# A change to a kernel

A Trainium2 kernel in Tile for eight cores. Each change is traced through the code before it is run; then its result is given, and at the end why.

## The inputs

From the reference program:

~~~python
kernel_name = 'mk_xattn_ffn_d1_seqx_r4_dd884b'
~~~

The reference program's inputs, by name, type and shape, before any split over the cores:

~~~text
x: bfloat16 [16, 100, 256]
ctx_1024: bfloat16 [16, 361, 256]
mask_Bx1x1xS2_ff1: bfloat16 [16, 1, 1, 361]
L0_xattn_wq: bfloat16 [256, 256]
L0_xattn_bq: bfloat16 [256]
L0_xattn_wk: bfloat16 [256, 256]
L0_xattn_bk: bfloat16 [256]
L0_xattn_wv: bfloat16 [256, 256]
L0_xattn_bv: bfloat16 [256]
L0_xattn_wo: bfloat16 [256, 256]
L0_xattn_bo: bfloat16 [256]
L0_ffn_norm_g: bfloat16 [256]
L0_ffn_norm_b: bfloat16 [256]
L0_ffn_slot_g: bfloat16 [256]
L0_ffn_slot_b: bfloat16 [256]
L0_ffn_scale: bfloat16 [1]
L0_ffn_slot_embeds: bfloat16 [16, 64, 256]
L0_ffn_Wg: bfloat16 [16, 256, 512]
L0_ffn_bg: bfloat16 [16, 512]
L0_ffn_Wu: bfloat16 [16, 256, 512]
L0_ffn_bu: bfloat16 [16, 512]
L0_ffn_Wd: bfloat16 [16, 512, 256]
L0_ffn_bd: bfloat16 [16, 256]
~~~

## The kernel

This version passes the check below.

~~~python
from concourse import mybir, bass
from concourse.masks import make_identity
from concourse.libnrt import (
    PhysicalAddress,
    get_dma_mask_from_physical,
    logical_to_physical_core_id,
)
BF = mybir.dt.bfloat16
F32 = mybir.dt.float32
I32 = mybir.dt.int32
ACT = mybir.ActivationFunctionType
ALU = mybir.AluOpType
AX = mybir.AxisListType
ENG = mybir.EngineType
CORES = ("core_a", "core_b", "hbm")
def input_shard_spec():
    return {
        "x": (CORES, None, None),
        "ctx_1024": (CORES, None, None),
        "mask_Bx1x1xS2_ff1": (CORES, None, None, None),
        "L0_ffn_slot_embeds": (CORES, None, None),
    }
B, N, D, S2, H, HD = 2, 100, 256, 361, 16, 16
E, SL, F = 16, 64, 512
KT = [(0, 128), (128, 128), (256, 105)]
EPS = 1e-5
LIM = 280.0
NW = 14
def kernel(tc, ins, outs):
    nc = tc.nc
    out = outs[0]
    x, ctx, mask = ins["x"], ins["ctx_1024"], ins["mask_Bx1x1xS2_ff1"]
    g = lambda n: ins["L0_" + n]
    with tc.sbuf_pool(name="cst", bufs=1) as cp, tc.sbuf_pool(name="rot", bufs=2) as rp:
        ident = cp.tile([128, 128], BF, name="ident")
        ones = cp.tile([128, 128], BF, name="ones")
        ones_row = ones[0:1, :]
        nhalf = cp.tile([128, 2], F32, name="nhalf")
        warm = cp.tile([1, 2], F32, name="warm")
        mrow = cp.tile([B, 384], BF, name="mrow")
        msel = cp.tile([B, B, N], BF, name="msel")
        x_sb = cp.tile([N, B, D], BF, name="x_sb")
        ctx_sb = cp.tile([128, B, 3, D], BF, name="ctx_sb")
        w_sb = {nm: cp.tile([128, 2, D], BF, name=nm + "_sb") for nm in ("wk", "wq", "wv", "wo")}
        se_sb = cp.tile([128, 1, D], BF, name="se_sb")
        rows = cp.tile([1, 2, D], BF, name="rows")
        vrow = cp.tile([10, 128], BF, name="vrow")
        sc_row = cp.tile([1, 1], BF, name="sc_row")
        brow = cp.tile([128, 128], BF, name="brow")
        row = lambda nm: g(nm)[:].rearrange("(o d) -> o d", o=1)
        def ld_w(nm):
            nc.sync.dma_start(out=w_sb[nm][:], in_=g("xattn_" + nm)[:, :].rearrange("(k p) d -> p k d", p=128))
        def ld_ctx(b):
            nc.sync.dma_start(out=ctx_sb[:, b, 0:2, :], in_=ctx[b, 0:256, :].rearrange("(t p) d -> p t d", p=128))
        ctx_ms = tc.manual_schedule(engines={ENG.PE, ENG.Activation, ENG.DVE, ENG.Pool, ENG.SP})
        ctx_ms.__enter__()
        make_identity(nc, ident[:])
        nc.vector.memset(ones[:], 1.0)
        nc.vector.memset(nhalf[:], -0.5)
        nc.vector.memset(mrow[:, S2:], 0.0)
        nc.sync.dma_start(out=x_sb[:], in_=x[:, :, :].rearrange("b n d -> n b d"))
        ld_ctx(0)
        nc.scalar.dma_start(out=ctx_sb[0:105, 0, 2, :], in_=ctx[0, 256:361, :])
        nc.scalar.activation(out=warm[:], in_=nhalf[0:1, 0:2], func=ACT.Exp)
        ld_w("wk")
        nc.gpsimd.dma_start(out=rows[:, 0, :], in_=row("xattn_bq"))
        nc.gpsimd.dma_start(out=mrow[:, 0:S2], in_=mask[:, 0, 0, :])
        ld_w("wq")
        ld_ctx(1)
        nc.sync.dma_start(out=ctx_sb[0:105, 1, 2, :], in_=ctx[1, 256:361, :])
        nc.sync.dma_start(out=se_sb[:, 0, :], in_=g("ffn_slot_embeds")[:, :, :].rearrange("e s d -> (e s) d"))
        ld_w("wv")
        ld_w("wo")
        vr = lambda i, nm: nc.gpsimd.dma_start(out=vrow[2 * i:2 * i + 2, :], in_=g(nm)[:].rearrange("(k p) -> k p", p=128))
        vr(0, "ffn_slot_g")
        vr(1, "ffn_slot_b")
        nc.gpsimd.dma_start(out=sc_row[:], in_=g("ffn_scale")[:].rearrange("(o d) -> o d", o=1))
        bo_row = cp.tile([1, D], BF, name="bo_row")
        def ld_late():
            vr(4, "xattn_bv")
            nc.gpsimd.dma_start(out=bo_row[:], in_=row("xattn_bo"))
            vr(2, "ffn_norm_g")
            vr(3, "ffn_norm_b")
            nc.gpsimd.memset(vaug[:, :, :, :, HD:HD + 1], 1.0)
            nc.gpsimd.dma_start(out=brow[0:64, :], in_=g("ffn_bg")[:, :].rearrange("e (c p) -> (e c) p", p=128))
            nc.gpsimd.dma_start(out=brow[64:128, :], in_=g("ffn_bu")[:, :].rearrange("e (c p) -> (e c) p", p=128))
            nc.gpsimd.dma_start(out=bd_sb[:], in_=g("ffn_bd")[:, :])
        bd_sb = cp.tile([16, D], BF, name="bd_sb")
        wg_sb, wu_sb, wd_sb = [], [], []
        def ld_experts():
            for e in range(E):
                t1 = cp.tile([128, 2, F], BF, tag="wg", bufs=NW, name="wg")
                t2 = cp.tile([128, 2, F], BF, tag="wu", bufs=NW, name="wu")
                t3 = cp.tile([128, 4, D], BF, tag="wd", bufs=NW, name="wd")
                if e == 0:
                    nc.gpsimd.memset(t1[:, 0, 0:1], 0.0)
                nc.sync.dma_start(out=t1[:], in_=g("ffn_Wg")[e].rearrange("(k p) f -> p k f", p=128))
                nc.sync.dma_start(out=t2[:], in_=g("ffn_Wu")[e].rearrange("(k p) f -> p k f", p=128))
                nc.sync.dma_start(out=t3[:], in_=g("ffn_Wd")[e].rearrange("(c p) o -> p c o", p=128))
                wg_sb.append(t1); wu_sb.append(t2); wd_sb.append(t3)
        hsel = cp.tile([128, 8], BF, name="hsel")
        hmask = cp.tile([128, 4], BF, name="hmask")
        xn = cp.tile([N, B, D], BF, name="xn")
        x1 = cp.tile([N, B, D], F32, name="x1")
        xnT = cp.tile([128, 2, B * N], BF, name="xnT")
        vcol = cp.tile([128, 10], F32, name="vcol")
        bvc = cp.tile([128, 2], BF, name="bvc")
        bcol = cp.tile([128, 128], F32, name="bcol")
        mb = cp.tile([128, B, 3], F32, name="mb")
        mbs = cp.tile([128, B, 3], F32, name="mbs")
        maxm = cp.tile([B, 1], F32, name="maxm")
        ctxT = cp.tile([128, B, 2, S2], BF, name="ctxT")
        KTt = cp.tile([128, B, 2, S2], BF, name="KTt")
        qbd = cp.tile([128, 2, B, 4, N], BF, name="qbd")
        vaug = cp.tile([128, B, 3, H, HD + 1], BF, name="vaug")
        se1 = cp.tile([128, 2, 128], BF, name="se1")
        seT = cp.tile([128, 8, 2, 128], BF, name="seT")
        PT = [cp.tile([128, 3, H * N], BF, name=f"pt{b}") for b in range(B)]
        on = cp.tile([N, B, D], BF, name="on")
        ot = cp.tile([128, B, 2, N], BF, name="ot")
        xn2 = cp.tile([N, B, D], BF, name="xn2")
        xhT = cp.tile([128, B, 2, N], BF, name="xhT")
        Ebn = cp.tile([N, B, E * SL], BF, name="Ebn")
        esum = cp.tile([N, B, E], BF, name="esum")
        esT = cp.tile([E, B, N], BF, name="esT")
        rs_ = cp.tile([N, B], F32, name="rs_")
        ET = cp.tile([128, B, 8, N], BF, name="ET")
        sT = cp.tile([128, 2, E, 128], BF, name="sT")
        every = cp.tile([N, 8, B * D], BF, name="every")
        def ln_stats_a(src, n, eps_a, eps_b, tag):
            P = src.shape[0]
            st = rp.tile([128, 2, 6], F32, name="st_" + tag, bufs=1)
            mv = rp.tile([128, 2, 2], F32, name="mv_" + tag, bufs=1)
            vv = rp.tile([128, 2], F32, name="vv_" + tag, bufs=1)
            for i in range(n):
                nc.vector.bn_stats(out=st[:P, i, :], in_=src[:, i, :])
                nc.vector.bn_aggr(out=mv[:P, i, :], in_=st[:P, i, :])
            nc.vector.tensor_scalar(out=vv[:P, :n], in0=mv[:P, :n, 1], scalar1=eps_a, scalar2=eps_b, op0=ALU.mult, op1=ALU.add)
            return mv, vv
        def ln_stats_b(vv, P, n, tag):
            rs = rp.tile([128, 2], F32, name="rs_" + tag, bufs=1)
            nc.gpsimd.tensor_tensor(out=rs[:P, :n], in0=vv[:P, :n], in1=nhalf[:P, :n], op=ALU.pow)
            return rs
        def ln_stats(src, n, eps_a, eps_b, tag):
            mv, vv = ln_stats_a(src, n, eps_a, eps_b, tag)
            return mv, ln_stats_b(vv, src.shape[0], n, tag)
        def ln_apply(eng, dst, src, mv, rs, i, P):
            eng.tensor_scalar(out=dst, in0=src, scalar1=mv[:P, i, 0:1], scalar2=rs[:P, i:i + 1], op0=ALU.subtract, op1=ALU.mult)
        sg = lambda k: vcol[:, 0 + k:1 + k]
        sb_ = lambda k: vcol[:, 2 + k:3 + k]
        ng = lambda k: vcol[:, 4 + k:5 + k]
        nb = lambda k: vcol[:, 6 + k:7 + k]
        class Gate:
            def __init__(self, b, p0, p1, accum=True):
                self.b, self.p0, self.n, self.accum = b, p0, p1 - p0, accum
            def logits(self, m):
                self.lt = lt = m[:, 0:self.n * N].rearrange("p (t n) -> p t n", t=self.n)
                for t in range(self.n):
                    for k in range(2):
                        nc.tensor.matmul(lt[:, t, :], seT[:, self.p0 + t, k, :], xhT[:, self.b, k, :], start=t == 0 and k == 0, stop=True, skip_group_check=True)
            def top(self):
                self.nmx = rp.tile([128, 4], BF, name="nmx", bufs=4)
                nc.vector.tensor_reduce(out=self.nmx[:, 0:self.n], in_=self.lt, axis=AX.X, op=ALU.max, negate=True)
            def shift(self):
                n = self.n
                nc.tensor.matmul(self.lt, ident[:], self.nmx[:, 0:n].rearrange("p (t o) -> p t o", o=1).broadcast_to([128, n, N]),
                                 start=False, stop=True, skip_group_check=True)
                self.DT = rp.tile([128, 4, N], BF, name="DT", bufs=5)
                self.cs = rp.tile([128, 4], F32, name="cs", bufs=5)
            def exp(self, t=None):
                if self.accum:
                    for t in range(self.n) if t is None else (t,):
                        nc.scalar.activation(out=self.DT[:, t, :], in_=self.lt[:, t, :], func=ACT.Exp, accum_out=self.cs[:, t:t + 1])
                else:
                    nc.scalar.activation(out=self.DT[:, 0:self.n, :], in_=self.lt, func=ACT.Exp)
            def norm(self):
                n = self.n
                DT, cs = self.DT[:, 0:n, :], self.cs[:, 0:n]
                if not self.accum:
                    nc.vector.tensor_reduce(out=cs, in_=DT, axis=AX.X, op=ALU.add)
                nc.vector.reciprocal(cs, cs)
                nc.vector.tensor_tensor(out=DT, in0=DT, in1=cs.rearrange("p (t o) -> p t o", o=1).broadcast_to([128, n, N]), op=ALU.mult)
            def flip(self, m, cpy):
                for t in range(self.n):
                    nc.tensor.transpose(m[:N, t * 128:(t + 1) * 128], self.DT[:, t, :], ident[:])
                self.Dn = rp.tile([N, 512], BF, name="Dn", bufs=5)
                cpy(self.Dn[:, 0:self.n * 128], m[:N, 0:self.n * 128])
            def slots(self, m, k, eng):
                b, w = self.b, self.n * 128
                nc.tensor.matmul(m[:, 0:w], xn2[:, b, k * 128:(k + 1) * 128], self.Dn[:, 0:w], start=True, stop=True)
                dst = sT[:, k, 2 * self.p0:2 * self.p0 + 2 * self.n, b * SL:(b + 1) * SL]
                src = m[:, 0:w].rearrange("p (e s) -> p e s", s=SL)
                if eng is nc.scalar:
                    nc.scalar.activation(out=dst, in_=src, func=ACT.Identity, bias=nb(k), scale=ng(k))
                else:
                    nc.vector.tensor_scalar(out=dst, in0=src, scalar1=ng(k), scalar2=nb(k), op0=ALU.mult, op1=ALU.add)
        class Combine:
            def __init__(self, b):
                self.b = b
                self.rmm = rp.tile([N, 1], F32, name="rmm")
            def logits(self, m):
                self.m = m
                for hf in range(2):
                    for k in range(2):
                        nc.tensor.matmul(m[:N, hf, :], xhT[:, self.b, k, :], seT[:, hf * 4:hf * 4 + 4, k, :], start=k == 0, stop=k == 1)
            def top(self):
                nc.vector.tensor_reduce(out=self.rmm[:], in_=self.m[:N, :, :], axis=AX.XY, op=ALU.max, negate=True)
            def exp(self):
                nc.scalar.activation(out=Ebn[:, self.b, :].rearrange("p (h c) -> p h c", h=2), in_=self.m[:N, :, :], func=ACT.Exp,
                                     bias=self.rmm[:], accum_out=rs_[:, self.b:self.b + 1])
            def flip(self, m, cpy):
                for p in range(8):
                    nc.tensor.transpose(m[:, p * N:(p + 1) * N], Ebn[:, self.b, p * 128:(p + 1) * 128], ident[:N, :N])
                cpy(ET[:, self.b, :, :], m[:, 0:8 * N].rearrange("p (e n) -> p e n", e=8))
            def expert_sums(self, hf):
                with nc.allow_low_precision("weights of the output bias"):
                    nc.vector.tensor_reduce(out=esum[:, self.b, hf * 8:hf * 8 + 8], in_=Ebn[:, self.b, hf * 512:(hf + 1) * 512].rearrange("p (e s) -> p e s", e=8), axis=AX.X, op=ALU.add)
        vcopy = lambda o, i: nc.vector.tensor_copy(o, i)
        acopy = lambda o, i: nc.scalar.copy(o, i)
        def av(b, o, hs):
            pt = PT[b]
            for h in hs:
                w = N if h % 8 == 7 else 128
                for t, (k0, kn) in enumerate(KT):
                    nc.tensor.matmul(o[:w, h * 17:(h + 1) * 17], pt[:kn, t, h * N:h * N + w], vaug[:kn, b, t, h, :], start=t == 0, stop=t == 2)
        def av_out(b, o):
            ov = o[:N, 0:H * 17].rearrange("p (h c) -> p h c", h=H)
            rz = rp.tile([N, H], F32, name="rz")
            nc.vector.reciprocal(rz[:], ov[:, :, 16])
            nc.vector.tensor_tensor(out=on[:, b, :].rearrange("p (h c) -> p h c", h=H), in0=ov[:, :, 0:HD],
                                    in1=rz[:].rearrange("p (h o) -> p h o", o=1).broadcast_to([N, H, HD]), op=ALU.mult)
        def wo_flip(b, m, cpy):
            mo = m[:].rearrange("p (k c) -> p k c", k=2)
            for k in range(2):
                nc.tensor.transpose(mo[:, k, 0:N], on[:, b, k * 128:(k + 1) * 128], ident[:N, :N])
            cpy(ot[:, b, :, :], mo[:, :, 0:N])
        def wo_mm(b, m):
            nc.tensor.matmul(m[:N, 0:D], ones_row[:, 0:N], rows[:, 1, :], start=True, stop=False)
            for k in range(2):
                nc.tensor.matmul(m[:N, 0:D], ot[:, b, k, :], w_sb["wo"][:, k, :], start=False, stop=k == 1)
            nc.vector.tensor_tensor(out=x1[:, b, :], in0=m[:N, 0:D], in1=x_sb[:, b, :], op=ALU.add)
        def ln2_stats(b):
            return ln_stats(x1[:, b:b + 1, :], 1, 1.0 + EPS, EPS * EPS, f"x1{b}")
        def ln2_apply(b, st):
            mv, rs = st
            ln_apply(nc.vector, xn2[:, b, :], x1[:, b, :], mv, rs, 0, N)
        def ln2_flip(b, m):
            for k in range(2):
                nc.tensor.transpose(m[:, k * 128:k * 128 + N], xn2[:, b, k * 128:(k + 1) * 128], ident[:N, :N])
            for k in range(2):
                nc.scalar.activation(out=xhT[:, b, k, :], in_=m[:, k * 128:k * 128 + N], func=ACT.Identity, bias=nb(k), scale=ng(k))
        with tc.psum_pool(name="psA", bufs=1) as pp:
            def m_tile(dt=F32):
                return pp.tile([128, 512] if dt == F32 else [128, 1024], dt, tag="m", bufs=4, name="m")
            def s_tile():
                return pp.tile([128, 2, 512], F32, tag="s", bufs=2, name="s")
            def ctx_flip(b):
                ms = [m_tile(BF), m_tile(BF)]
                for k in range(2):
                    for t, (k0, kn) in enumerate(KT):
                        nc.tensor.transpose(ms[k][:, k0:k0 + kn], ctx_sb[:kn, b, t, k * 128:(k + 1) * 128], ident[:kn, :kn])
                return ms
            def ctx_copy(b, ms, cpy):
                for k in range(2):
                    cpy[k](ctxT[:, b, k, :], ms[k][:, 0:S2])
            qmx = cp.tile([128, 2, B], F32, name="qmx")
            kmx = cp.tile([128, 2, B], F32, name="kmx")
            flag = [cp.tile([1, 1], I32, name=f"flag{b}") for b in range(B)]
            def k_mm(b, ms):
                for k in range(2):
                    for gg in range(2):
                        nc.tensor.matmul(ms[gg][:, 0:S2], w_sb["wk"][:, k, gg * 128:(gg + 1) * 128], ctxT[:, b, k, :], start=k == 0, stop=k == 1)
            def k_max(b, ms, gg):
                nc.vector.tensor_reduce(out=kmx[:, gg, b:b + 1], in_=ms[gg][:, 0:S2], axis=AX.X, op=ALU.max, apply_absolute_value=True)
            def k_out(b, ms, gg, cpy):
                cpy(KTt[:, b, gg, :], ms[gg][:, 0:S2])
            def q_mm(gg, m):
                for k in range(2):
                    nc.tensor.matmul(m[:, 0:B * N], w_sb["wq"][:, k, gg * 128:(gg + 1) * 128], xnT[:, k, :], start=k == 0, stop=False)
                nc.tensor.matmul(m[:, 0:B * N], rows[:, 0, gg * 128:(gg + 1) * 128], ones_row[:, 0:1].broadcast_to([1, B * N]), start=False, stop=True)
            def q_max(m, gg):
                nc.vector.tensor_reduce(out=qmx[:, gg, :], in_=m[:, 0:B * N].rearrange("p (b q) -> p b q", b=B), axis=AX.X, op=ALU.max, apply_absolute_value=True)
            qsb = cp.tile([128, 2, N], BF, name="qsb")
            def q_out(src, gg, b):
                nc.vector.tensor_tensor(
                    out=qbd[:, gg, b, :, :],
                    in0=src.rearrange("p (o q) -> p o q", o=1).broadcast_to([128, 4, N]),
                    in1=hmask[:].rearrange("p (j o) -> p j o", o=1).broadcast_to([128, 4, N]), op=ALU.mult)
            def guard_a(b):
                pr = rp.tile([128, 2, 8], BF, name="pr")
                kq = rp.tile([128, 2], F32, name="kq")
                nc.vector.tensor_tensor(out=kq[:], in0=kmx[:, :, b], in1=qmx[:, :, b], op=ALU.mult)
                nc.vector.tensor_tensor(out=pr[:], in0=hsel[:].rearrange("p (o h) -> p o h", o=1).broadcast_to([128, 2, 8]),
                                        in1=kq[:].rearrange("p (g o) -> p g o", o=1).broadcast_to([128, 2, 8]), op=ALU.mult)
                m = m_tile()
                nc.tensor.matmul(m[:, 0:16], ones[:], pr[:].rearrange("p g h -> p (g h)"), start=True, stop=True)
                return m
            def guard_b(b, m):
                bd = rp.tile([128, 1], F32, name="bd")
                nc.vector.tensor_reduce(out=bd[:], in_=m[:, 0:16], axis=AX.X, op=ALU.max)
                fl = rp.tile([128, 1], F32, name="fl")
                nc.vector.tensor_scalar(out=fl[:], in0=bd[:], scalar1=LIM, scalar2=-1e30, op0=ALU.is_gt, op1=ALU.mult)
                nc.vector.tensor_scalar(out=mbs[:, b, :], in0=mb[:, b, :], scalar1=fl[:], scalar2=None, op0=ALU.add)
                nc.vector.tensor_scalar(out=flag[b][:], in0=bd[0:1, :], scalar1=LIM, scalar2=None, op0=ALU.is_gt)
            def v_mm(b, t):
                k0, kn = KT[t]
                m = m_tile()
                for k in range(2):
                    nc.tensor.matmul(m[:kn, 0:D], ctxT[:, b, k, k0:k0 + kn], w_sb["wv"][:, k, :], start=k == 0, stop=k == 1)
                return m
            def v_proj(b, t, cpy):
                v_out(b, t, v_mm(b, t), cpy)
            def v_out(b, t, m, cpy):
                kn = KT[t][1]
                cpy(vaug[:kn, b, t, :, 0:HD], m[:kn, 0:D].rearrange("p (h c) -> p h c", h=H))
            S = {}
            def score(b, i):
                gg, t = i // 3, i % 3
                k0, kn = KT[t]
                s = S[b, i] = s_tile()
                for r in range(2):
                    nc.tensor.matmul(s[:kn, r, 0:4 * N], KTt[64 * r:64 * r + 64, b, gg, k0:k0 + kn],
                                     qbd[64 * r:64 * r + 64, gg, b, :, :], start=True, stop=True)
            def exp(b, i):
                gg, t = i // 3, i % 3
                kn = KT[t][1]
                nc.scalar.activation(
                    out=PT[b][:kn, t, gg * 8 * N:(gg + 1) * 8 * N].rearrange("p (r c) -> p r c", r=2),
                    in_=S.pop((b, i))[:kn, :, 0:4 * N], func=ACT.Exp, bias=mbs[:kn, b, t:t + 1], scale=0.25)
            def fallback(b):
                pt = PT[b]
                fv = nc.values_load(flag[b][0:1, 0:1], engines=[ENG.PE, ENG.Activation, ENG.DVE], skip_runtime_bounds_check_because="only compared with zero")
                with tc.If(fv != 0):
                    nm = rp.tile([N, H], BF, name="nm", bufs=1)
                    for h in range(H):
                        m = m_tile()
                        gg, r, j = h // 8, (h // 4) % 2, h % 4
                        nc.tensor.matmul(m[:N, 0:S2], qbd[64 * r:64 * r + 64, gg, b, j, :], KTt[64 * r:64 * r + 64, b, gg, :], start=True, stop=False)
                        nc.tensor.matmul(m[:N, 0:S2], msel[:, b, :], mrow[:, 0:S2], start=False, stop=True)
                        nc.vector.tensor_reduce(out=nm[:, h:h + 1], in_=m[:N, 0:S2], axis=AX.X, op=ALU.max, negate=True)
                    for gg in range(2):
                        dg = rp.tile([N, 8, N], BF, name="dg", bufs=1)
                        nc.vector.tensor_tensor(out=dg[:], in0=ident[:N, 0:N].rearrange("p (o q) -> p o q", o=1).broadcast_to([N, 8, N]),
                                                in1=nm[:, gg * 8:gg * 8 + 8].rearrange("p (h o) -> p h o", o=1).broadcast_to([N, 8, N]), op=ALU.mult)
                        for t, (k0, kn) in enumerate(KT):
                            for r in range(2):
                                m = m_tile()
                                nc.tensor.matmul(m[:kn, 0:4 * N], KTt[64 * r:64 * r + 64, b, gg, k0:k0 + kn],
                                                 qbd[64 * r:64 * r + 64, gg, b, :, :], start=True, stop=False)
                                nc.tensor.matmul(m[:kn, 0:4 * N], ones[:N, 0:kn], dg[:, 4 * r:4 * r + 4, :], start=False, stop=True)
                                c = (gg * 8 + r * 4) * N
                                nc.scalar.activation(out=pt[:kn, t, c:c + 4 * N], in_=m[:kn, 0:4 * N], func=ACT.Exp, bias=mb[:kn, b, t:t + 1], scale=0.25)
            def warm_up(n, m):
                for _ in range(n):
                    nc.tensor.matmul(m[:, 0:128], ones[:], ones[:], start=True, stop=True)
            sw = s_tile()
            warm_up(24, sw[:, 0, :])
            with nc.allow_low_precision("exact 0/1 sums"):
                nc.vector.tensor_reduce(out=hsel[:], in_=ident[:].rearrange("p (j c) -> p j c", j=8), axis=AX.X, op=ALU.add)
                nc.vector.tensor_tensor(out=hmask[:], in0=hsel[:, 0:4], in1=hsel[:, 4:8], op=ALU.add)
            nc.vector.tensor_copy(msel[:], ident[0:B, 0:B].rearrange("p (b o) -> p b o", o=1).broadcast_to([B, B, N]))
            mv, rs = ln_stats(x_sb, B, 1.0, EPS, "x")
            ld_late()
            ctx_copy(0, ctx_flip(0), [acopy, acopy])
            for b in range(B):
                ln_apply(nc.vector, xn[:, b, :], x_sb[:, b, :], mv, rs, b, N)
            m = m_tile(BF)
            mq = m[:].rearrange("p (k c) -> p k c", k=2)
            sk = s_tile()
            ks0 = [sk[:, 0, :], sk[:, 1, :]]
            k_mm(0, ks0)
            for b in range(B):
                for k in range(2):
                    nc.tensor.transpose(mq[:, k, b * N:(b + 1) * N], xn[:, b, k * 128:(k + 1) * 128], ident[:N, :N])
            acopy(xnT[:], mq[:, :, 0:B * N])
            nc.vector.tensor_reduce(out=maxm[:], in_=mrow[:, 0:S2], axis=AX.X, op=ALU.max)
            nc.vector.tensor_scalar(out=mrow[:, 0:S2], in0=mrow[:, 0:S2], scalar1=maxm[:], scalar2=4e9, op0=ALU.subtract, op1=ALU.mult)
            k_max(0, ks0, 0)
            k_max(0, ks0, 1)
            cm = ctx_flip(1)
            k_out(0, ks0, 0, acopy)
            k_out(0, ks0, 1, acopy)
            sq = s_tile()
            qs = [sq[:, 0, :], sq[:, 1, :]]
            for gg in range(2):
                q_mm(gg, qs[gg])
            q_max(qs[0], 0)
            q_max(qs[1], 1)
            vm = [v_mm(0, 0), v_mm(0, 1)]
            mg = guard_a(0)
            for t in range(3):
                nc.tensor.matmul(mg[:, 16 + 2 * t:18 + 2 * t], mrow[:, t * 128:(t + 1) * 128], ident[0:B, 0:B], start=True, stop=True)
            ctx_copy(1, cm, [acopy, acopy])
            for t in range(2):
                v_out(0, t, vm[t], acopy)
            vm = v_mm(0, 2)
            q_out(qs[0][:, 0:N], 0, 0)
            v_out(0, 2, vm, acopy)
            nc.vector.tensor_scalar(out=mb[:].rearrange("p b t -> p t b"), in0=mg[:, 16:22].rearrange("p (t b) -> p t b", b=B), scalar1=0.25, scalar2=None, op0=ALU.mult)
            guard_b(0, mg)
            score(0, 0)
            q_out(qs[1][:, 0:N], 1, 0)
            acopy(qsb[:], sq[:, :, N:2 * N])
            exp(0, 0)
            ks1 = [m_tile(), m_tile()]
            k_mm(1, ks1)
            score(0, 1)
            exp(0, 1)
            k_max(1, ks1, 0)
            k_max(1, ks1, 1)
            for gg in range(2):
                k_out(1, ks1, gg, vcopy)
            m = m_tile(BF)
            nc.tensor.transpose(m[:, 0:10], vrow[0:10, :], ident[:10, :10])
            ms = m_tile()
            nc.tensor.matmul(ms[:, 0:1], ones_row, sc_row[:], start=True, stop=True)
            score(0, 2)
            exp(0, 2)
            score(0, 3)
            exp(0, 3)
            mg = guard_a(1)
            smv, sst = ln_stats_a(se_sb, 1, 1.0, EPS, "se")
            vm = v_mm(1, 0)
            guard_b(1, mg)
            srs = ln_stats_b(sst, 128, 1, "se")
            q_out(qsb[:, 0, :], 0, 1)
            vcopy(vcol[:], m[:, 0:10])
            scl = rp.tile([128, 1], F32, name="scl", bufs=1)
            vcopy(scl[:], ms[:, 0:1])
            sen = rp.tile([128, D], BF, name="sen", bufs=1)
            ln_apply(nc.vector, sen[:], se_sb[:, 0, :], smv, srs, 0, 128)
            nc.vector.tensor_scalar(out=vcol[:, 0:4], in0=vcol[:, 0:4], scalar1=scl[:], scalar2=None, op0=ALU.mult)
            vcopy(bvc[:], vcol[:, 8:10])
            v_out(1, 0, vm, vcopy)
            score(0, 4)
            exp(0, 4)
            m = m_tile(BF)
            for k in range(2):
                nc.tensor.transpose(m[:, k * 128:(k + 1) * 128], sen[:, k * 128:(k + 1) * 128], ident[:])
            for k in range(2):
                nc.vector.tensor_scalar(out=se1[:, k, :], in0=m[:, k * 128:(k + 1) * 128], scalar1=sg(k), scalar2=sb_(k), op0=ALU.mult, op1=ALU.add)
            with tc.collective(replica_groups=[list(range(8))], shared_outs=[seT[:]], sems=1) as cc:
                (recv,) = cc.sems
                cc.remote_dma_broadcast_einops(seT[:].rearrange("p r k c -> p r (k c)"), se1[:].rearrange("p k c -> p (k c)"), remote_sem=recv, repeat="R p f -> S p R f")
                cc.wait_inc(recv, 16, acquire=[seT[:]])
            ld_experts()
            score(0, 5)
            exp(0, 5)
            q_out(qsb[:, 1, :], 1, 1)
            fallback(0)
            score(1, 0)
            exp(1, 0)
            v_proj(1, 1, vcopy)
            score(1, 1)
            exp(1, 1)
            v_proj(1, 2, vcopy)
            score(1, 2)
            exp(1, 2)
            o = m_tile()
            av(0, o, range(0, 4))
            score(1, 3)
            exp(1, 3)
            av(0, o, range(4, 8))
            score(1, 4)
            exp(1, 4)
            av(0, o, range(8, 14))
            score(1, 5)
            exp(1, 5)
            av(0, o, range(14, 16))
            av_out(0, o)
            m = m_tile()
            for k in range(2):
                nc.tensor.matmul(m[0:1, 0:D], bvc[:, k:k + 1], w_sb["wo"][:, k, :], start=k == 0, stop=k == 1)
            nc.vector.tensor_tensor(out=rows[:, 1, :], in0=m[0:1, 0:D], in1=bo_row[:], op=ALU.add)
            wo_flip(0, m_tile(BF), vcopy)
            fallback(1)
        G0a, G0b = Gate(0, 0, 4), Gate(0, 4, 8, False)
        G1a, G1b, G1c = Gate(1, 0, 2), Gate(1, 2, 4, False), Gate(1, 4, 8, False)
        C = [Combine(b) for b in range(B)]
        with tc.psum_pool(name="psB", bufs=1, reuse_waits="tile") as pp:
            def m_tile(dt=F32):
                return pp.tile([128, 512] if dt == F32 else [128, 1024], dt, tag="m", bufs=6, name="m2")
            def y_tile():
                return pp.tile([128, 2, 512], F32, tag="y", bufs=1, name="y")
            o = m_tile()
            wo_mm(0, m_tile())
            st0 = ln2_stats(0)
            av(1, o, range(0, 16))
            m = m_tile(BF)
            nc.tensor.transpose(m[:, 0:128], brow[:], ident[:])
            ln2_apply(0, st0)
            av_out(1, o)
            ln2_flip(0, m_tile(BF))
            wo_flip(1, m_tile(BF), vcopy)
            vcopy(bcol[:], m[:, 0:128])
            C[0].logits(y_tile())
            C[0].top()
            wo_mm(1, m_tile())
            G0a.logits(m_tile())
            st1 = ln2_stats(1)
            G0a.top()
            C[0].exp()
            G0a.shift()
            G0a.exp(0)
            G0a.exp(1)
            G0b.logits(m_tile())
            ln2_apply(1, st1)
            ln2_flip(1, m_tile(BF))
            G0a.exp(2)
            G0a.exp(3)
            G0b.top()
            G1a.logits(m_tile())
            G1a.top()
            C[1].logits(y_tile())
            G1a.shift()
            G1a.exp()
            G0a.norm()
            G0b.shift()
            G0b.exp()
            G1a.norm()
            C[1].top()
            G0a.flip(m_tile(BF), acopy)
            G1b.logits(m_tile())
            G1c.logits(m_tile())
            G1a.flip(m_tile(BF), vcopy)
            G1b.top()
            G1c.top()
            C[1].exp()
            G0a.slots(m_tile(), 0, nc.scalar)
            G0a.slots(m_tile(), 1, nc.scalar)
            G1a.slots(m_tile(), 0, nc.vector)
            G1a.slots(m_tile(), 1, nc.vector)
            G1b.shift()
            G1b.exp()
            G1c.shift()
            G1c.exp()
            y = y_tile()
            ga, hT, eo = {}, {}, {}
            def gate_up(e):
                pg = m_tile()
                pu = m_tile()
                for c in range(4):
                    for k in range(2):
                        nc.tensor.matmul(pg[:, c * 128:(c + 1) * 128], wg_sb[e][:, k, c * 128:(c + 1) * 128], sT[:, k, e, :], start=k == 0, stop=k == 1)
                for c in range(4):
                    for k in range(2):
                        nc.tensor.matmul(pu[:, c * 128:(c + 1) * 128], wu_sb[e][:, k, c * 128:(c + 1) * 128], sT[:, k, e, :], start=k == 0, stop=k == 1)
                ga[e] = rp.tile([128, 4, 128], BF, name="ga", bufs=3)
                hT[e] = rp.tile([128, 4, 128], BF, name="hT", bufs=3)
                for c in range(4):
                    nc.scalar.activation(out=ga[e][:, c, :], in_=pg[:, c * 128:(c + 1) * 128], func=ACT.Gelu, bias=bcol[:, e * 4 + c:e * 4 + c + 1])
                for c in range(4):
                    nc.vector.scalar_tensor_tensor(out=hT[e][:, c, :], in0=pu[:, c * 128:(c + 1) * 128], scalar=bcol[:, 64 + e * 4 + c:64 + e * 4 + c + 1],
                                                   in1=ga[e][:, c, :], op0=ALU.add, op1=ALU.mult)
            def down(e):
                po = m_tile()
                for c in range(4):
                    nc.tensor.matmul(po[:, 0:D], hT[e][:, c, :], wd_sb[e][:, c, :], start=c == 0, stop=c == 3)
                if e % 2 == 0:
                    eo[e // 2] = rp.tile([128, B, D], BF, name="eo", bufs=2)
                r = 64 * (e % 2)
                acopy(eo[e // 2][r:r + 64, 0, :], po[0:64, 0:D])
                vcopy(eo[e // 2][r:r + 64, 1, :], po[64:128, 0:D])
            def combine(p):
                for b in range(B):
                    nc.tensor.matmul(y[:N, b, 0:D], ET[:, b, p, :], eo[p][:, b, :], start=p == 0, stop=False)
            for i in range(E + 1):
                if i < E:
                    gate_up(i)
                if i >= 1:
                    down(i - 1)
                if i == 0:
                    G1b.norm()
                    G0b.norm()
                if i == 1:
                    G1b.flip(m_tile(BF), vcopy)
                    C[0].flip(m_tile(BF), acopy)
                if i == 2:
                    G1b.slots(m_tile(), 0, nc.vector)
                    G1b.slots(m_tile(), 1, nc.scalar)
                    C[1].flip(m_tile(BF), vcopy)
                if i == 3:
                    G0b.flip(m_tile(BF), acopy)
                    G1c.norm()
                if i == 4:
                    G1c.flip(m_tile(BF), acopy)
                    G0b.slots(m_tile(), 0, nc.vector)
                if i == 5:
                    G0b.slots(m_tile(), 1, nc.scalar)
                    G1c.slots(m_tile(), 0, nc.vector)
                if i == 6:
                    G1c.slots(m_tile(), 1, nc.scalar)
                if i == 7:
                    nc.gpsimd.memset(every[:], 0.0)
                if 7 <= i < 11:
                    C[(i + 1) % 2].expert_sums((i - 7) // 2)
                if i == 11:
                    m = m_tile(BF)
                    for b in range(B):
                        nc.tensor.transpose(m[:E, b * N:(b + 1) * N], esum[:, b, :], ident[:N, :N])
                    vcopy(esT[:], m[:E, 0:B * N].rearrange("p (b n) -> p b n", b=B))
                if i >= 4 and i % 2 == 0:
                    combine(i // 2 - 2)
                if i == 13:
                    for b in range(B):
                        nc.tensor.matmul(y[:N, b, 0:D], esT[:, b, :], bd_sb[:], start=False, stop=False)
            for b in range(B):
                nc.tensor.matmul(y[:N, b, 0:D], ET[:, b, 7, :], eo[7][:, b, :], start=False, stop=True)
            ctx_ms.__exit__(None, None, None)
            mine = cp.tile([N, B, D], BF, name="mine")
            ry = cp.tile([N, B], F32, name="ry")
            nc.vector.reciprocal(ry[:], rs_[:])
            for b in range(B):
                nc.vector.scalar_tensor_tensor(out=mine[:, b, :], in0=y[:N, b, 0:D], scalar=ry[:, b:b + 1], in1=x1[:, b, :], op0=ALU.mult, op1=ALU.add)
        ov = out[:, :, :].rearrange("(r b) n d -> n r b d", b=B)
        with tc.collective(replica_groups=[list(range(8))], shared_outs=[every[:]], sems=1) as cc:
            (recv,) = cc.sems
            for arm in tc.SwitchCoreId([ENG.Pool], n=256):
                rank = arm.logical % 8
                base = arm.logical - rank
                phys = [logical_to_physical_core_id(base + r, arm.node_id_4) for r in range(8)]
                masks = [get_dma_mask_from_physical(p, phys[0]) for p in phys]
                if rank:
                    pa = PhysicalAddress.from_phys(phys[0])
                    cc.remote_dma(every[:, rank, :], mine[:].rearrange("p b d -> p (b d)"), remote_sem=recv,
                                  pid=pa.pnc, routing_id=pa.rid, dma_engine_mask=masks[rank])
                else:
                    cc.wait_entry_barrier(synchronizes=[every[:]])
                    cc.wait_inc(recv, sum(bin(m).count("1") for m in masks[1:]), acquire=[every[:]])
        nc.sync.dma_start(out=ov[:, 0, :, :], in_=mine[:])
        nc.sync.dma_start(out=ov[:, 1:8, :, :], in_=every[:, 1:8, :].rearrange("p r (b d) -> p r b d", b=B))
~~~

## The check

Each version is built for the chip and then run in the instruction-level simulator with its race detector on. The run must end, and the outputs must be finite and agree with the reference within bounds. A version can fail by a data race, a semaphore race, a deadlock, NaN or inf, wrong values, a read of memory that it has not written, or a refusal by the build. The simulator fills memory that was never written with NaN and refuses most reads of bytes that still belong to an earlier tile. Tile gives a tile its slot at its first write; tiles of one tag take their slots in the order in which the code first writes them, while other ready work may be reordered; a deadlock over slots is found when the kernel is built.

## Change 1, to the kernel above

~~~diff
--- before.py
+++ after.py
@@ -238,6 +238,7 @@
             nc.tensor.matmul(m[:N, 0:D], ones_row[:, 0:N], rows[:, 1, :], start=True, stop=False)
             for k in range(2):
                 nc.tensor.matmul(m[:N, 0:D], ot[:, b, k, :], w_sb["wo"][:, k, :], start=False, stop=k == 1)
+        def wo_add(b, m):
             nc.vector.tensor_tensor(out=x1[:, b, :], in0=m[:N, 0:D], in1=x_sb[:, b, :], op=ALU.add)
         def ln2_stats(b):
             return ln_stats(x1[:, b:b + 1, :], 1, 1.0 + EPS, EPS * EPS, f"x1{b}")
@@ -251,7 +252,8 @@
                 nc.scalar.activation(out=xhT[:, b, k, :], in_=m[:, k * 128:k * 128 + N], func=ACT.Identity, bias=nb(k), scale=ng(k))
         with tc.psum_pool(name="psA", bufs=1) as pp:
             def m_tile(dt=F32):
-                return pp.tile([128, 512] if dt == F32 else [128, 1024], dt, tag="m", bufs=4, name="m")
+                return pp.tile([128, 512] if dt == F32 else [128, 1024], dt, tag="m", bufs=3, name="m")
+            ws = pp.tile([128, 512], F32, tag="w", bufs=1, name="ws")
             def s_tile():
                 return pp.tile([128, 2, 512], F32, tag="s", bufs=2, name="s")
             def ctx_flip(b):
@@ -286,13 +288,13 @@
                     out=qbd[:, gg, b, :, :],
                     in0=src.rearrange("p (o q) -> p o q", o=1).broadcast_to([128, 4, N]),
                     in1=hmask[:].rearrange("p (j o) -> p j o", o=1).broadcast_to([128, 4, N]), op=ALU.mult)
-            def guard_a(b):
+            def guard_a(b, m=None):
                 pr = rp.tile([128, 2, 8], BF, name="pr")
                 kq = rp.tile([128, 2], F32, name="kq")
                 nc.vector.tensor_tensor(out=kq[:], in0=kmx[:, :, b], in1=qmx[:, :, b], op=ALU.mult)
                 nc.vector.tensor_tensor(out=pr[:], in0=hsel[:].rearrange("p (o h) -> p o h", o=1).broadcast_to([128, 2, 8]),
                                         in1=kq[:].rearrange("p (g o) -> p g o", o=1).broadcast_to([128, 2, 8]), op=ALU.mult)
-                m = m_tile()
+                m = m_tile() if m is None else m
                 nc.tensor.matmul(m[:, 0:16], ones[:], pr[:].rearrange("p g h -> p (g h)"), start=True, stop=True)
                 return m
             def guard_b(b, m):
@@ -302,17 +304,13 @@
                 nc.vector.tensor_scalar(out=fl[:], in0=bd[:], scalar1=LIM, scalar2=-1e30, op0=ALU.is_gt, op1=ALU.mult)
                 nc.vector.tensor_scalar(out=mbs[:, b, :], in0=mb[:, b, :], scalar1=fl[:], scalar2=None, op0=ALU.add)
                 nc.vector.tensor_scalar(out=flag[b][:], in0=bd[0:1, :], scalar1=LIM, scalar2=None, op0=ALU.is_gt)
-            def v_mm(b, t):
+            def v_mm(b, t, m):
                 k0, kn = KT[t]
-                m = m_tile()
                 for k in range(2):
-                    nc.tensor.matmul(m[:kn, 0:D], ctxT[:, b, k, k0:k0 + kn], w_sb["wv"][:, k, :], start=k == 0, stop=k == 1)
-                return m
-            def v_proj(b, t, cpy):
-                v_out(b, t, v_mm(b, t), cpy)
+                    nc.tensor.matmul(m[:kn, :], ctxT[:, b, k, k0:k0 + kn], w_sb["wv"][:, k, :], start=k == 0, stop=k == 1)
             def v_out(b, t, m, cpy):
                 kn = KT[t][1]
-                cpy(vaug[:kn, b, t, :, 0:HD], m[:kn, 0:D].rearrange("p (h c) -> p h c", h=H))
+                cpy(vaug[:kn, b, t, :, 0:HD], m[:kn, :].rearrange("p (h c) -> p h c", h=H))
             S = {}
             def score(b, i):
                 gg, t = i // 3, i % 3
@@ -350,11 +348,10 @@
                                 nc.tensor.matmul(m[:kn, 0:4 * N], ones[:N, 0:kn], dg[:, 4 * r:4 * r + 4, :], start=False, stop=True)
                                 c = (gg * 8 + r * 4) * N
                                 nc.scalar.activation(out=pt[:kn, t, c:c + 4 * N], in_=m[:kn, 0:4 * N], func=ACT.Exp, bias=mb[:kn, b, t:t + 1], scale=0.25)
-            def warm_up(n, m):
+            def warm_up(n):
                 for _ in range(n):
-                    nc.tensor.matmul(m[:, 0:128], ones[:], ones[:], start=True, stop=True)
-            sw = s_tile()
-            warm_up(24, sw[:, 0, :])
+                    nc.tensor.matmul(ws[:, 0:128], ones[:], ones[:], start=True, stop=True)
+            warm_up(24)
             with nc.allow_low_precision("exact 0/1 sums"):
                 nc.vector.tensor_reduce(out=hsel[:], in_=ident[:].rearrange("p (j c) -> p j c", j=8), axis=AX.X, op=ALU.add)
                 nc.vector.tensor_tensor(out=hmask[:], in0=hsel[:, 0:4], in1=hsel[:, 4:8], op=ALU.add)
@@ -386,54 +383,64 @@
                 q_mm(gg, qs[gg])
             q_max(qs[0], 0)
             q_max(qs[1], 1)
-            vm = [v_mm(0, 0), v_mm(0, 1)]
+            v1, v2 = m_tile(), m_tile()
+            v_mm(0, 0, v1[:, 0:D])
+            v_mm(0, 1, v1[:, D:])
+            v_mm(0, 2, v2[:, 0:D])
             mg = guard_a(0)
             for t in range(3):
                 nc.tensor.matmul(mg[:, 16 + 2 * t:18 + 2 * t], mrow[:, t * 128:(t + 1) * 128], ident[0:B, 0:B], start=True, stop=True)
             ctx_copy(1, cm, [acopy, acopy])
-            for t in range(2):
-                v_out(0, t, vm[t], acopy)
-            vm = v_mm(0, 2)
+            v_out(0, 0, v1[:, 0:D], acopy)
+            v_out(0, 1, v1[:, D:], acopy)
+            v_mm(1, 0, v2[:, D:])
             q_out(qs[0][:, 0:N], 0, 0)
-            v_out(0, 2, vm, acopy)
+            v_out(0, 2, v2[:, 0:D], acopy)
+            v_out(1, 0, v2[:, D:], acopy)
             nc.vector.tensor_scalar(out=mb[:].rearrange("p b t -> p t b"), in0=mg[:, 16:22].rearrange("p (t b) -> p t b", b=B), scalar1=0.25, scalar2=None, op0=ALU.mult)
             guard_b(0, mg)
             score(0, 0)
             q_out(qs[1][:, 0:N], 1, 0)
             acopy(qsb[:], sq[:, :, N:2 * N])
             exp(0, 0)
+            v3 = m_tile()
             ks1 = [m_tile(), m_tile()]
             k_mm(1, ks1)
             score(0, 1)
             exp(0, 1)
+            v_mm(1, 1, v3[:, 0:D])
+            v_mm(1, 2, v3[:, D:])
             k_max(1, ks1, 0)
             k_max(1, ks1, 1)
             for gg in range(2):
                 k_out(1, ks1, gg, vcopy)
-            m = m_tile(BF)
-            nc.tensor.transpose(m[:, 0:10], vrow[0:10, :], ident[:10, :10])
-            ms = m_tile()
-            nc.tensor.matmul(ms[:, 0:1], ones_row, sc_row[:], start=True, stop=True)
             score(0, 2)
             exp(0, 2)
+            warm_up(3)
+            mg = guard_a(1, m_tile())
+            smv, sst = ln_stats_a(se_sb, 1, 1.0, EPS, "se")
+            m = mg[:, 32:43]
+            nc.tensor.matmul(m[:, 0:10], vrow[0:10, :], ident[:10, :10], start=True, stop=True)
+            nc.tensor.matmul(m[:, 10:11], ones_row, sc_row[:], start=True, stop=True)
             score(0, 3)
             exp(0, 3)
-            mg = guard_a(1)
-            smv, sst = ln_stats_a(se_sb, 1, 1.0, EPS, "se")
-            vm = v_mm(1, 0)
+            warm_up(5)
             guard_b(1, mg)
             srs = ln_stats_b(sst, 128, 1, "se")
-            q_out(qsb[:, 0, :], 0, 1)
             vcopy(vcol[:], m[:, 0:10])
             scl = rp.tile([128, 1], F32, name="scl", bufs=1)
-            vcopy(scl[:], ms[:, 0:1])
+            vcopy(scl[:], m[:, 10:11])
+            q_out(qsb[:, 0, :], 0, 1)
             sen = rp.tile([128, D], BF, name="sen", bufs=1)
             ln_apply(nc.vector, sen[:], se_sb[:, 0, :], smv, srs, 0, 128)
             nc.vector.tensor_scalar(out=vcol[:, 0:4], in0=vcol[:, 0:4], scalar1=scl[:], scalar2=None, op0=ALU.mult)
             vcopy(bvc[:], vcol[:, 8:10])
-            v_out(1, 0, vm, vcopy)
             score(0, 4)
             exp(0, 4)
+            warm_up(4)
+            score(0, 5)
+            exp(0, 5)
+            v_out(1, 1, v3[:, 0:D], vcopy)
             m = m_tile(BF)
             for k in range(2):
                 nc.tensor.transpose(m[:, k * 128:(k + 1) * 128], sen[:, k * 128:(k + 1) * 128], ident[:])
@@ -444,34 +451,36 @@
                 cc.remote_dma_broadcast_einops(seT[:].rearrange("p r k c -> p r (k c)"), se1[:].rearrange("p k c -> p (k c)"), remote_sem=recv, repeat="R p f -> S p R f")
                 cc.wait_inc(recv, 16, acquire=[seT[:]])
             ld_experts()
-            score(0, 5)
-            exp(0, 5)
-            q_out(qsb[:, 1, :], 1, 1)
+            warm_up(3)
+            v_out(1, 2, v3[:, D:], vcopy)
             fallback(0)
             score(1, 0)
             exp(1, 0)
-            v_proj(1, 1, vcopy)
+            q_out(qsb[:, 1, :], 1, 1)
+            warm_up(3)
             score(1, 1)
             exp(1, 1)
-            v_proj(1, 2, vcopy)
+            o = m_tile()
+            av(0, o, range(0, 4))
             score(1, 2)
             exp(1, 2)
-            o = m_tile()
-            av(0, o, range(0, 4))
+            warm_up(3)
+            av(0, o, range(4, 8))
             score(1, 3)
             exp(1, 3)
-            av(0, o, range(4, 8))
+            warm_up(3)
+            av(0, o, range(8, 12))
             score(1, 4)
             exp(1, 4)
-            av(0, o, range(8, 14))
-            score(1, 5)
-            exp(1, 5)
-            av(0, o, range(14, 16))
+            av(0, o, range(12, 16))
             av_out(0, o)
             m = m_tile()
             for k in range(2):
                 nc.tensor.matmul(m[0:1, 0:D], bvc[:, k:k + 1], w_sb["wo"][:, k, :], start=k == 0, stop=k == 1)
             nc.vector.tensor_tensor(out=rows[:, 1, :], in0=m[0:1, 0:D], in1=bo_row[:], op=ALU.add)
+            score(1, 5)
+            exp(1, 5)
+            warm_up(3)
             wo_flip(0, m_tile(BF), vcopy)
             fallback(1)
         G0a, G0b = Gate(0, 0, 4), Gate(0, 4, 8, False)
@@ -482,54 +491,57 @@
                 return pp.tile([128, 512] if dt == F32 else [128, 1024], dt, tag="m", bufs=6, name="m2")
             def y_tile():
                 return pp.tile([128, 2, 512], F32, tag="y", bufs=1, name="y")
-            o = m_tile()
-            wo_mm(0, m_tile())
+            yc = y_tile()
+            m, o, mw = m_tile(BF), m_tile(), m_tile()
+            nc.tensor.transpose(m[:, 0:128], brow[:], ident[:])
+            av(1, o, range(0, 8))
+            vcopy(bcol[:], m[:, 0:128])
+            wo_mm(0, mw)
+            wo_add(0, mw)
             st0 = ln2_stats(0)
-            av(1, o, range(0, 16))
-            m = m_tile(BF)
-            nc.tensor.transpose(m[:, 0:128], brow[:], ident[:])
+            av(1, o, range(8, 16))
             ln2_apply(0, st0)
+            ln2_flip(0, m_tile(BF))
             av_out(1, o)
-            ln2_flip(0, m_tile(BF))
             wo_flip(1, m_tile(BF), vcopy)
-            vcopy(bcol[:], m[:, 0:128])
-            C[0].logits(y_tile())
-            C[0].top()
-            wo_mm(1, m_tile())
-            G0a.logits(m_tile())
+            m0 = m_tile()
+            mw = m_tile()
+            G0a.logits(m0)
+            wo_mm(1, mw)
+            C[0].logits(yc)
+            G0a.top()
+            wo_add(1, mw)
+            G0a.shift()
+            G0a.exp()
             st1 = ln2_stats(1)
-            G0a.top()
-            C[0].exp()
-            G0a.shift()
-            G0a.exp(0)
-            G0a.exp(1)
             G0b.logits(m_tile())
+            G0b.top()
+            G0b.shift()
+            G0b.exp()
             ln2_apply(1, st1)
             ln2_flip(1, m_tile(BF))
-            G0a.exp(2)
-            G0a.exp(3)
-            G0b.top()
+            C[0].top()
             G1a.logits(m_tile())
+            C[0].exp()
             G1a.top()
-            C[1].logits(y_tile())
+            G0a.norm()
             G1a.shift()
             G1a.exp()
-            G0a.norm()
-            G0b.shift()
-            G0b.exp()
-            G1a.norm()
-            C[1].top()
-            G0a.flip(m_tile(BF), acopy)
+            f0, f1 = m_tile(BF), m_tile(BF)
+            C[1].logits(y_tile())
             G1b.logits(m_tile())
             G1c.logits(m_tile())
-            G1a.flip(m_tile(BF), vcopy)
+            G1a.norm()
+            G0a.flip(f0, acopy)
+            G1a.flip(f1, acopy)
+            C[1].top()
             G1b.top()
             G1c.top()
+            G1a.slots(m_tile(), 0, nc.scalar)
+            G1a.slots(m_tile(), 1, nc.scalar)
+            G0a.slots(m_tile(), 0, nc.scalar)
+            G0a.slots(m_tile(), 1, nc.vector)
             C[1].exp()
-            G0a.slots(m_tile(), 0, nc.scalar)
-            G0a.slots(m_tile(), 1, nc.scalar)
-            G1a.slots(m_tile(), 0, nc.vector)
-            G1a.slots(m_tile(), 1, nc.vector)
             G1b.shift()
             G1b.exp()
             G1c.shift()
~~~

### Trace

1. The hunks in order.
 - `wo_mm` loses its add, which becomes `wo_add`.
 - psA: tag m goes from 4 to 3 banks; a new tag w (`ws`) takes one.
 - `guard_a` takes an optional tile; `v_mm` takes a target AP; `v_proj` goes; `v_out` reads `m[:kn, :]`.
 - `warm_up` writes `ws`; `sw` goes.
 - V products are packed two to a bank: v1, v2, v3.
 - The vrow transpose and scale product move into `mg[:, 32:43]` as fp32 matmuls.
 - score(0,5), `q_out(qsb[:, 1, :], 1, 1)`, score(1,5) and the `av(0, ...)` pieces move; warm-ups are inserted.
 - psB's front is reordered around `yc`, `m0`, `mw`, `f0`, `f1`.

2. PSUM space. psA holds m 3 + w 1 + s 2×2 = 8 banks. psB holds m 6 + y 2 = 8. Each [128, 512] fp32 tile is 2 KiB, one bank. The sum is exactly eight both times, so it fits.

3. m slots at the start of psA. ctx_flip(0) takes A and B, the xn transposes take C, and `cm` takes A and B again after ctx_copy(0). v1 takes C after `acopy(xnT[:], ...)`. Is v2 stuck, since both cm tiles are live and `ctx_copy(1, cm, ...)` stands later in the code? PE stops at `v_mm(0, 2, v2[:, 0:D])` until ScalarE runs ctx_copy(1). ScalarE has only the k_out(0) copies in front of that, fed by PE's earlier k_mm(0). So A frees, then B for mg. PE waits on ScalarE, but ScalarE does not wait on that PE work: no cycle.

4. The packed halves. `v_mm(0, 1, v1[:, D:])` has start=True in a bank that already holds v1's first half. The Trainium skill's PSUM page says this clears the bits over the bank, not the data. The first half's k=0 and k=1 matmuls are both complete by program order, so nothing accumulates there afterwards. `v_mm(1, 0, v2[:, D:])` is the same after v_mm(0,2), and v3 is written in full before either read. Shapes: `m[:105, :]` of a 256-column AP is 105×256, rearranged to 16×16, matching `vaug[:kn, b, t, :, 0:HD]`.

5. Could `v_mm(1, 0, v2[:, D:])` collide with ScalarE's read of v2? The read `v_out(0, 2, v2[:, 0:D], acopy)` is coded after that matmul, and Tile serializes a same-bank pair of two engines within one tensor. Its operand ctxT[:, 1] is written by ctx_copy(1), three lines earlier. The ordering is there.

6. The next m slots. v3 = m_tile() is called first, but `k_mm(1, ks1)` writes first, so ks1 takes two of the slots of v1, v2 and mg, and v3 takes the third. The sen tile takes ks1[1]'s or mg's slot. No wait points at later work.

7. The shared guard bank. Columns 0:16 hold the bound, 32:42 the vrow result, 42 the scale. lhsT `vrow[0:10, :]` is K=10, M=128; rhs ident[:10, :10] gives [128, 10] in fp32, legal for PSUM. Each later start leaves data in place, and the three column ranges are disjoint. vrow's ten rows are rows 0-3 from the first two `vr` calls and 4-9 from ld_late, all issued before; a bf16 value times 1 is exact. guard_b(1), vcol and scl then read written columns only.

8. The s slots. With `sw` gone, sk takes the first slot and sq the second. score(0,0) follows k_out(0). score(0,1) needs sq free: its last readers, `q_out(qs[1][:, 0:N], 1, 0)` and `acopy(qsb[:], ...)`, precede it. From there score i needs exp i-2. score(0,5) needs exp(0,3), and score(1,5) needs exp(1,3); both are ahead.

9. Does a score read qbd too soon? `q_out(qsb[:, 0, :], 0, 1)` precedes score(1,0). The gg=1 half is written after exp(1,0), while score(1,3) is its first reader. exp(0,5) still stands before fallback(0), and exp(1,5) before fallback(1), so a fallback still overwrites the plain result. av(0) starts after fallback(0).

10. The fallback blocks with three m slots. Before fallback(0), VectorE reads the sen tile and v3 out; before fallback(1), wo_flip's tile is copied out. Inside, each m is written by PE and drained by one op before it cycles, so three slots suffice.

11. `ws` is written only by PE and never read, with start=True each time, so nothing consumes its contents. Its writes are in program order on one engine.

12. psB's first tiles. Write order: brow's m, o, mw, ln2_flip(0), wo_flip(1), m0: six. The second mw needs a slot; brow's m was copied to bcol, and the old mw read by `wo_add(0, mw)` before rebinding. Both wo_mm calls have their wo_add, so x1 is complete for both b before ln2_stats.

13. Gates. `G0a.logits(m0)` sets start once; shift accumulates into m0, which no other start touches between. nmx has 4 buffers for five tops; G0a.shift has released the first before G1c.top. DT, cs and Dn have five.

14. Cycle check on y and the queues. `C[1].logits(y_tile())` needs C[0].exp, which needs C[0].top, behind `ln2_apply(1, st1)` and G0b.top on VectorE. Those need wo_mm(1) and G0b.logits, both earlier on PE. ln2_flip(1) on ScalarE stands behind G0b.exp, fed by G0b.shift before it on PE. The chain runs one way.

15. f0 and f1 are first written after G1b.logits and G1c.logits. With those two live, four slots remain for f0, f1 and four slots() tiles. The last two wait for the acopy of f0 and f1, which ScalarE meets before the slots activations. C[1].exp follows and frees y for the final accumulator, first written at i=4.

16. Forecast: no fault found. The riskiest access is the v2 slot taken while both cm tiles are live; `ctx_copy(1, cm, [acopy, acopy])`, independent of the stalled PE work, closes it. The shared-bank starts close because every earlier group is finished.

Verdict before the run: it passes the check (chance of passing: 86 in 100).

### Result

The version passed the check.

## Why change 1 passed

A near version deadlocked:

~~~text
concourse.bass_interp.DeadlockException: Deadlock detected!
Tile m_508 (needed by I-506, BassTileConditionalBlock from kernel.py::331) is waiting for a slot of tag 'm' (without tag= or offset=, a tile's tag is its name) of pool 'psA' (bufs=3); only 1 of that tag's slots is held (by m_313), but this control-flow block can't start until as many are free as its body uses.
Tile wg_486 (needed by I-489, InstDMACopy from kernel.py::97) is waiting for a slot of tag 'wg' (without tag= or offset=, a tile's tag is its name) of pool 'cst' (bufs=14); all of that tag's slots are held by wg_401, wg_408, wg_414, wg_420, wg_426, wg_432, wg_438, wg_444, wg_450, wg_456, wg_462, wg_468, wg_474, wg_480.
[cut]
~~~

From that version to this one:

~~~diff
--- before.py
+++ after.py
@@ -453,9 +453,9 @@
             ld_experts()
             warm_up(3)
+            v_out(1, 2, v3[:, D:], vcopy)
             fallback(0)
             score(1, 0)
             exp(1, 0)
             q_out(qsb[:, 1, :], 1, 1)
-            v_out(1, 2, v3[:, D:], vcopy)
             warm_up(3)
             score(1, 1)
~~~

The easiest place to break is `fallback(0)`. Its `tc.If` body draws `m` tiles, and the near version's message states the rule: the control-flow block "can't start until as many are free as its body uses". Change 1 cuts tag `m` of psA from `bufs=4` to `bufs=3`, and the body makes far more than three tiles in turn. In the message one held slot of the three is enough to stop the block, so it needs all three free.

In the near version `v_out(1, 2, v3[:, D:], vcopy)` stood after `fallback(0)`. The tile v3, filled by `v_mm(1, 1, ...)` and `v_mm(1, 2, ...)`, still had a reader coded behind the block, so its slot could not be released first. The message shows one slot held, by m_313, while the block waits for m_508; v3 is the only `m` tile written before the block that is read after it. The `wg` line likely follows from this: all 14 buffers are full because the experts' matmuls lie behind the blocked code.

In this version the copy precedes `fallback(0)`. The sen tile is read by the `se1` operations and ks1 and `mg` are drained earlier, so all three slots can come free. Before `fallback(1)`, `o` is read by `av_out(0, o)`, the rows tile by its add, and `wo_flip(0, m_tile(BF), vcopy)` copies its tile out.

On a chip. No chip run of this version is shown, and a pass in the simulator leaves that open.

The trace in hindsight. Step 10 decided it: it saw that VectorE reads v3 and the sen tile out before `fallback(0)`, and wo_flip's tile before `fallback(1)`. Its reason, "three slots suffice" because each m drains before it cycles, stops short of the message's rule that the slots must be free before the block starts.

Step 3 holds: the write order is v1, v2, `mg`; C is v1's, and ctx_copy(1) frees A for v2 and then B for `mg`.

The pass settles the doubts over slot cycles in steps 6, 14 and 15 for the build.

To carry over. When a pool tag shrinks around a Tile `If` whose body uses at least as many tiles of that tag as it has slots, in a `tc.manual_schedule` region like this one, check that each tile of the tag written before the block has its last reader coded before it, since the block waits for all the slots its body uses.
